# Tidying pass over the attention and MLP kernel: a renamed constants semaphore, the turn list, the fold waits of the first projection, and the slot selection for the second stage's input transposes

A Trainium2 kernel in raw Bass, reviewed for correctness before it was run.

## The reference

~~~python
import numpy as np
import jax
import jax.numpy as jnp
def _softmax(x, axis=-1):
    return jax.nn.softmax(x, axis=axis)
def _gelu(x):
    return jax.nn.gelu(x, approximate=True)
def _silu(x):
    return jax.nn.silu(x)
def _sigmoid(x):
    return jax.nn.sigmoid(x)
def _layernorm(x, axis=-1, eps=1e-05):
    m = jnp.mean(x, axis=axis, keepdims=True)
    v = jnp.var(x, axis=axis, keepdims=True)
    return (x - m) / jnp.sqrt(v + eps)
def _scatter_add(tgt, idx, src, axis=0):
    return tgt.at[idx].add(src)
def _segment_sum(src, seg, n):
    return jax.ops.segment_sum(src, seg, n)
kernel_name = 'mk_seq_postln_d1_jaxref_r4_20a0b9'
def setup_inputs(seed: int=0):
    np.random.seed(seed)
    _w = jnp.asarray
    def _L0_attn_setup():
        import jax, jax.numpy as jnp
        import numpy as np
        HIDDEN = 512
        KEY = 512
        EPS = 1e-05
        key = jax.random.key(seed)
        k1, k2, k3 = jax.random.split(key, 3)
        B, S = (4, 512)
        x = jax.random.normal(k1, (B, S, HIDDEN), dtype=jnp.float32)
        bq = 1.0 / np.sqrt(HIDDEN)
        qkv = jax.random.uniform(k2, (HIDDEN, KEY * 3), minval=-bq, maxval=bq, dtype=jnp.float32)
        bo = 1.0 / np.sqrt(KEY)
        o_proj = jax.random.uniform(k3, (KEY, HIDDEN), minval=-bo, maxval=bo, dtype=jnp.float32)
        gamma = jnp.ones((HIDDEN,), dtype=jnp.float32)
        beta = jnp.zeros((HIDDEN,), dtype=jnp.float32)
        return {'x': x, 'qkv': qkv, 'o_proj': o_proj, 'gamma': gamma, 'beta': beta}
    _L0_attn_in = _L0_attn_setup()
    def _L0_ffn_setup():
        import jax, jax.numpy as jnp
        import numpy as np
        TOP_K = 2
        key = jax.random.key(seed)
        ks = jax.random.split(key, 5)
        B, S, D, INTER, E = (4, 512, 512, 512, 8)
        x = jax.random.normal(ks[0], (B, S, D), dtype=jnp.float32)
        w1 = jax.random.normal(ks[1], (INTER, D), dtype=jnp.float32) * (1.0 / np.sqrt(D))
        w3 = jax.random.normal(ks[2], (INTER, INTER), dtype=jnp.float32) * (1.0 / np.sqrt(INTER))
        w2 = jax.random.normal(ks[3], (D, INTER), dtype=jnp.float32) * (1.0 / np.sqrt(INTER))
        wr = jax.random.normal(ks[4], (E, D), dtype=jnp.float32) * (1.0 / np.sqrt(D))
        return {'x': x, 'w1': w1, 'w3': w3, 'w2': w2, 'wr': wr}
    _L0_ffn_in = _L0_ffn_setup()
    _d = {'L0_attn_x': _L0_attn_in['x'], 'L0_attn_qkv': _L0_attn_in['qkv'], 'L0_attn_o_proj': _L0_attn_in['o_proj'], 'L0_attn_gamma': _L0_attn_in['gamma'], 'L0_attn_beta': _L0_attn_in['beta'], 'L0_ffn_w1': _L0_ffn_in['w1'], 'L0_ffn_w3': _L0_ffn_in['w3'], 'L0_ffn_w2': _L0_ffn_in['w2'], 'L0_ffn_wr': _L0_ffn_in['wr']}
    _x0 = _d['L0_attn_x']
    _d['L0_attn_x'] = jax.random.normal(jax.random.fold_in(jax.random.key(seed), 1), (4, 2048, 512), dtype=_x0.dtype)
    del _x0
    return _d
def reference(L0_attn_x, L0_attn_qkv, L0_attn_o_proj, L0_attn_gamma, L0_attn_beta, L0_ffn_w1, L0_ffn_w3, L0_ffn_w2, L0_ffn_wr):
    def _L0_attn_ref(x, qkv, o_proj, gamma, beta):
        import jax, jax.numpy as jnp
        import numpy as np
        HIDDEN = 512
        KEY = 512
        EPS = 1e-05
        residual = x
        mu = jnp.mean(x, axis=-1, keepdims=True)
        var = jnp.mean((x - mu) ** 2, axis=-1, keepdims=True)
        x_norm = (x - mu) / jnp.sqrt(var + EPS) * gamma + beta
        q = x_norm @ qkv[:, :KEY]
        k = x_norm @ qkv[:, KEY:2 * KEY]
        v = x_norm @ qkv[:, 2 * KEY:]
        scale = 1.0 / jnp.sqrt(jnp.float32(KEY))
        scores = jnp.einsum('bsk,btk->bst', q, k) * scale
        S_len = x.shape[1]
        causal = jnp.tril(jnp.ones((S_len, S_len), dtype=bool))
        scores = jnp.where(causal[None], scores, -jnp.inf)
        attn = jax.nn.softmax(scores, axis=-1)
        out = attn @ v
        out = out @ o_proj
        return out + residual
    def _L0_ffn_ref(x, w1, w3, w2, wr):
        import jax, jax.numpy as jnp
        import numpy as np
        TOP_K = 2
        B, S, D = x.shape
        xr = x.reshape(-1, D)
        route_probs = jax.nn.softmax(xr @ wr.T, axis=-1)
        routes_k, indices_k = jax.lax.top_k(route_probs, TOP_K)
        gates = routes_k / jnp.sum(routes_k, axis=-1, keepdims=True)
        h = jax.nn.silu(xr @ w1.T)
        h = jax.nn.silu(h @ w3.T)
        h = h @ w2.T
        out = jnp.zeros_like(xr)
        for k in range(TOP_K):
            out = out.at[indices_k[:, k]].add(gates[:, k:k + 1] * h)
        return out.reshape(B, S, D)
    x = L0_attn_x
    x = _layernorm(x + _L0_attn_ref(x, L0_attn_qkv, L0_attn_o_proj, L0_attn_gamma, L0_attn_beta), axis=-1)
    x = _layernorm(x + _L0_ffn_ref(x, L0_ffn_w1, L0_ffn_w3, L0_ffn_w2, L0_ffn_wr), axis=-1)
    return x
_drawn_inputs = setup_inputs
def setup_inputs(seed=0):
    import zlib
    import numpy as np
    out = dict(_drawn_inputs(seed))
    spreads = {'L0_attn_gamma': (1.0, 0.6), 'L0_attn_beta': (0.0, 0.504)}
    factors = {'L0_attn_qkv': 3.067, 'L0_attn_o_proj': 2.912, 'L0_ffn_w1': 8.0, 'L0_ffn_wr': 8.0}
    for name, (base, spread) in spreads.items():
        noise = np.random.default_rng([zlib.crc32(name.encode()), seed]).standard_normal(out[name].shape)
        drawn = base * np.exp(spread * noise) if base else spread * noise
        out[name] = jnp.asarray(drawn.astype(out[name].dtype))
    for name, factor in factors.items():
        out[name] = (out[name] * factor).astype(out[name].dtype)
    return out
~~~

## The kernel before

This version passed the check below.

Parts that the change does not touch are left out, as marked.

~~~python
from contextlib import ExitStack
import concourse.bass as bass
from concourse import mybir
from concourse.alu_op_type import AluOpType as ALU
F32 = mybir.dt.float32
F32R = mybir.dt.float32r
BF16 = mybir.dt.bfloat16
U32 = mybir.dt.uint32
ACT = mybir.ActivationFunctionType
AX = mybir.AxisListType
P = 128
D = 512
DC = D // P
EPS = 1e-5
MASKED = -3.0e38
E = 8
TOP_K = 2
DMA = 16
def attention_mlp(nc, x, wq_t, wk_t, wv_t, wo, gamma, beta, w1_t, w3_t, w2_t, wr_t, out):
    B, S = 4, x.shape[0] // 4
    TILES = S // P
    GROUP = 4
    GROUPS = TILES // GROUP
    SCALE = float(D) ** -0.5
    def chunks(t):
        return t // GROUP + 1
    def key_start(t, c):
        return GROUP * P * c - (P if c == chunks(t) - 1 and t % GROUP == 0 and t else 0)
    def width(t, c):
        return (key_start(t, c + 1) if c + 1 < chunks(t) else (t + 1) * P) - key_start(t, c)
    SLOTS = 4
    USES = TILES // SLOTS
    BEFORE = [sum(chunks(u) for u in range(t)) for t in range(TILES + 1)]
    CHUNKS = BEFORE[TILES]
    x1_scratch = nc.dram_tensor("x1_scratch", [B * S, D], F32, kind="Internal").ap()
    with ExitStack() as whole:
        def sb(name, shape, dt=F32, ctx=whole):
            return ctx.enter_context(nc.sbuf_tensor(name, shape, dt))
        def sem(name):
            return whole.enter_context(nc.semaphore(name))
        psum = whole.enter_context(nc.psum_tensor("psum", [P, 8, 512], F32))
        ident = sb("ident", [P, P])
        ident_bf = sb("ident_bf", [P, P], BF16)
        mask_bf = sb("mask_bf", [P, P], BF16)
        unused = sb("unused", [P, 1])
        minus_half = sb("minus_half", [P, 2])
        gamma_sb = sb("gamma_sb", [P, DC])
        beta_sb = sb("beta_sb", [P, DC])
# ... lines 49 to 56 left out
        stats = sb("stats", [P, 4, 6])
        meanvar = sb("meanvar", [P, 4, 2])
        eps = sb("eps", [P, 2])
        minus_one = sb("minus_one", [P, 2])
        var_eps = sb("var_eps", [P, 4])
        minus_mean = sb("minus_mean", [P, 4])
        rstd = sb("rstd", [P, 4])
        shift = sb("shift", [P, 4])
        xt_hi = sb("xt_hi", [P, DC, S], F32R, stage01)
        xt_lo = sb("xt_lo", [P, DC, S], F32R, stage01)
        affine = sb("affine", [P, 512], F32, stage01)
        tok = sb("tok", [P, SLOTS, D], F32, stage01)
        rowmax4 = sb("rowmax4", [P, 4], F32, stage01)
        rowmax = sb("rowmax", [P, 1], F32, stage01)
        bias = sb("bias", [P, 2], F32, stage01)
        sums4 = sb("sums4", [P, 2, 4], F32, stage01)
        rowsum = sb("rowsum", [P, 1], F32, stage01)
        rinv = sb("rinv", [P, 2], F32, stage01)
        setup = ExitStack()
        raw = [sb(f"raw{i}", [P, DC, D], F32, setup) for i in range(4)]
        raw_hi = [sb(f"raw_hi{i}", [P, DC, D], F32R, setup) for i in range(4)]
        raw_lo = [sb(f"raw_lo{i}", [P, DC, D], F32R, setup) for i in range(4)]
        setup.close()
        v_hi = sb("v_hi", [P, TILES, D], F32R, stage01)
        v_lo = sb("v_lo", [P, TILES, D], F32R, stage01)
        g_hi = sb("g_hi", [P, DC, GROUP * P], F32R, stage01)
        g_lo = sb("g_lo", [P, DC, GROUP * P], F32R, stage01)
        probs = sb("probs", [P, S], F32, stage01)
        pt_hi = sb("pt_hi", [P, 2, GROUP * P], F32R, stage01)
        pt_lo = sb("pt_lo", [P, 2, GROUP * P], F32R, stage01)
        stage01.close()
        TURN0 = 4
        ATTN = 6
        XBANK = 7
        consts_memset = sem("consts_memset")
        consts_ready = sem("consts_ready")
        half_ready = sem("half_ready")
        affine_loaded = sem("affine_loaded")
        PARTS = (slice(0, 1), slice(1, DC))
        weights_loaded = [[sem(f"weights_loaded{i}_{part}") for part in range(2)] for i in range(4)]
        weights_hi = sem("weights_hi")
        weights_split = sem("weights_split")
        fold_done = sem("fold_done")
        fold_hi = sem("fold_hi")
        fold_split = sem("fold_split")
        x_loaded = [sem(f"x_loaded{i}") for i in range(2)]
        x_normed = sem("x_normed")
        x_turned = sem("x_turned")
        affine_ready = sem("affine_ready")
        xt_hi_ready = sem("xt_hi_ready")
        xt_ready = sem("xt_ready")
        g_projected = sem("g_projected")
        g_hi_ready = sem("g_hi_ready")
        g_ready = sem("g_ready")
        v_projected = sem("v_projected")
        v_hi_ready = sem("v_hi_ready")
        v_ready = sem("v_ready")
        scores_ready = sem("scores_ready")
        bias_ready = sem("bias_ready")
        probs_ready = sem("probs_ready")
        probs_turned = sem("probs_turned")
        pt_hi_ready = sem("pt_hi_ready")
        pt_ready = sem("pt_ready")
        pv_done = sem("pv_done")
        res_loaded = [sem(f"res_loaded{i}") for i in range(SLOTS)]
        res_doubled = sem("res_doubled")
        attn_read = sem("attn_read")
        x1_ready = sem("x1_ready")
        x1_stored = [sem(f"x1_stored{i}") for i in range(SLOTS)]
        out_ready = sem("out_ready")
        out_stored = [sem(f"out_stored{i}") for i in range(SLOTS)]
        x_variance = sem("x_variance")
        x_rstd = sem("x_rstd")
        x_shift = sem("x_shift")
        variance_ready = sem("variance_ready")
        rstd_ready = sem("rstd_ready")
        shift_ready = sem("shift_ready")
        own = sem("own")
        PAIRS = TILES // 2
        FIRST_PAIRS = 3
        PEELED = 2
        XUNITS = 4
        def turn_bank(n):
            return TURN0 + n % 2
        TURNS = []
        for t in range(TILES):
            if t < GROUP:
                TURNS.append(("v", t))
            TURNS += [("v", t + 1 + j) for j in range(GROUP) if t % GROUP == GROUP - 1 and t + 1 < TILES]
            TURNS += [("p", t, c) for c in range(chunks(t))]
        def turn_use(t, c):
            return TURNS.index(("p", t, c))
        def v_use(tile):
            return TURNS.index(("v", tile))
        NG = B * S // (GROUP * P)
        stage2 = ExitStack()
        whole.enter_context(stage2)
        x1_in = sb("x1_in", [P, 2, GROUP, D], F32, stage2)
        x1t_hi = sb("x1t_hi", [P, DC, GROUP * P], F32R, stage2)
        x1t_lo = sb("x1t_lo", [P, DC, GROUP * P], F32R, stage2)
        h1_hi = sb("h1_hi", [P, DC, GROUP * P], F32R, stage2)
        h1_lo = sb("h1_lo", [P, DC, GROUP * P], F32R, stage2)
        wr_s = sb("wr_s", [P, DC, P], F32R, stage2)
        gates_s = sb("gates_s", [P, GROUP, P], F32R, stage2)
        h2_hi = sb("h2_hi", [P, 2, D], F32R, stage2)
        h2_lo = sb("h2_lo", [P, 2, D], F32R, stage2)
        wr_raw = sb("wr_raw", [P, DC, E], F32, stage2)
        taken = 2 * GROUP * D + 4 * DC * GROUP * P + DC * P + GROUP * P + 4 * D + DC * E
        sb("not_yet_free", [P, 2 * DC * S - taken + (1 + SLOTS) * D + 64], F32, stage2)
        act_f = sb("act_f", [P, 2, D], F32, stage2)
        logits_t = sb("logits_t", [P, GROUP * P], F32, stage2)
        fold_rows = sb("fold_rows", [P, P], F32, stage2)
        expert_f = sb("expert_f", [P, GROUP, E], F32, stage2)
        euler = sb("euler", [P, GROUP, E], F32, stage2)
        logits = sb("logits", [P, GROUP, E], F32, stage2)
        lmax = sb("lmax", [P, GROUP], F32, stage2)
        shifted = sb("shifted", [P, GROUP, E], F32, stage2)
        expo = sb("expo", [P, GROUP, E], F32, stage2)
        esum = sb("esum", [P, GROUP], F32, stage2)
        erec = sb("erec", [P, GROUP], F32, stage2)
        route = sb("route", [P, GROUP, E], F32, stage2)
        best = sb("best", [P, GROUP, 8], F32, stage2)
        best_at = sb("best_at", [P, GROUP, 8], U32, stage2)
        best_at_f = sb("best_at_f", [P, GROUP, 8], F32, stage2)
        chosen = sb("chosen", [P, TOP_K, GROUP, E], F32, stage2)
# ... lines 182 to 195 left out
        LOGIT = 4
        LOGIT_T = 5
        ACC = 7
        FINAL = 6
# ... lines 200 to 210 left out
        wr_split = sem("wr_split")
        x1_loaded = [sem(f"x1_loaded{i}") for i in range(2)]
        x1_turned = sem("x1_turned")
        x1t_hi_ready = sem("x1t_hi_ready")
# ... lines 215 to 239 left out
        def fold_bank(n):
            return n if n < 7 else 3
        def h2_bank(n):
            return (n + 2) % 4
        def split_product(pe, bank, ws, w_lo, ms, m_lo_, first, last, n=512):
            o = psum[:, bank, 0:n]
            pe.matmul(o, ws, ms, start=first, stop=False, skip_group_check=True)
            pe.matmul(o, w_lo, ms, start=False, stop=False, skip_group_check=True)
            return pe.matmul(o, ws, m_lo_, start=False, stop=last, skip_group_check=True)
        block = whole.enter_context(nc.Block())
        start_at_one = [*out_stored, out_ready, shift_ready, xt_ready, affine_ready, probs_turned, pv_done, probs_ready, pt_ready,
                        attn_read, h2_ready, h1_hi_ready, h2_hi_ready, logits_copied]
        @block.sync
        def _(sp):
# ... lines 254 to 269 left out
            def tile(b, t, before=True):
                slot = t % SLOTS
                sp.wait_ge(out_stored[slot], 1 + (b * USES + t // SLOTS) * DMA)
                sp.dma_start(tok[:, slot, :], x[bass.ds(b * S + t * P, P), :]).then_inc(res_loaded[slot], DMA)
                if t >= 2:
                    store_x1(b, t - 2)
# ... lines 276 to 284 left out
                for t in range(3, TILES):
                    tile(b, t)
                for t in range(3):
                    tile(b + 1, t)
            for t in range(3, TILES):
                tile(B - 1, t)
            for t in range(TILES - 2, TILES):
                store_x1(B - 1, t)
            for t in range(TILES - 3, TILES - 1):
                store_out(B - 1, t)
            for i in range(SLOTS):
                sp.wait_ge(x1_stored[i], B * USES * DMA)
            sp.wait_ge(pv_done, 1 + B * CHUNKS)
            sp.dma_start(w2_sb[:], w2_t.rearrange("(c p) n -> p c n", p=P)).then_inc(w2_loaded, DMA)
            sp.dma_start(rows[:], x1_scratch[0:E, :]).then_inc(rows_loaded, DMA)
            with sp.Fori(1, NG // 2) as h:
                for s in range(2):
                    sp.wait_ge(x1_turned, (2 * h - 1 + s) * DC)
                    sp.dma_start(x1_in[:, s], x1_scratch[bass.ds((2 * h + s) * 512, 512), :].rearrange("(t p) d -> p t d", p=P)).then_inc(x1_loaded[s], DMA)
            store_out(B - 1, TILES - 1)
            sp.wait_ge(rows_ready, 1)
            for i in range(SLOTS):
                sp.wait_ge(out_stored[i], 1 + B * USES * DMA)
            sp.dma_start(out[0:E, :], rows_out[:]).then_inc(rows_stored, DMA)
            sp.wait_ge(rows_stored, DMA)
        @block.gpsimd
        def _(pool):
            pool.memset(ident[:], 0.0).then_inc(consts_memset, 1)
            pool.memset(ident_bf[:], 0.0).then_inc(consts_memset, 1)
            pool.memset(mask_bf[:], 0.0).then_inc(consts_memset, 1)
            pool.wait_ge(consts_memset, 3)
            for m in (ident, ident_bf):
                pool.affine_select(out=m[:], in_=m[:], compare_op=ALU.not_equal, fill=1.0, base=0,
                                   pattern=[[-1, P]], channel_multiplier=1).then_inc(consts_ready, 1)
            pool.affine_select(out=mask_bf[:], in_=mask_bf[:], compare_op=ALU.is_ge, fill=MASKED, base=0,
                               pattern=[[-1, P]], channel_multiplier=1).then_inc(consts_ready, 1)
            pool.memset(minus_half[:], -0.5).then_inc(half_ready, 1)
            pool.memset(minus_one[:], -1.0).then_inc(half_ready, 1)
            pool.memset(eps[:], EPS).then_inc(half_ready, 1)
            pool.wait_ge(half_ready, 3)
            def scale_and_shift(a, z, rooted, roots_before, done):
                o = slice(0, z - a)
                pool.tensor_tensor(var_eps[:, a:z], meanvar[:, a:z, 1], eps[:, o], ALU.add).then_inc(rooted, 1)
                pool.tensor_tensor(minus_mean[:, a:z], meanvar[:, a:z, 0], minus_one[:, o], ALU.mult).then_inc(rooted, 1)
                pool.wait_ge(rooted, roots_before + 2)
                pool.tensor_tensor(rstd[:, a:z], var_eps[:, a:z], minus_half[:, o], ALU.pow).then_inc(rooted, 1)
                pool.wait_ge(rooted, roots_before + 3)
                pool.tensor_tensor(shift[:, a:z], minus_mean[:, a:z], rstd[:, a:z], ALU.mult).then_inc(done, 1)
            def norm_x(b, pair):
                n = b * PAIRS + pair
                pool.wait_ge(x_variance, n + 1)
                scale_and_shift(2, 4, x_rstd, n * 3, x_shift)
            def norm_behind(b, t, a=0, z=2):
                n = b * TILES + t
                pool.wait_ge(variance_ready, n + 1)
                if z == 2:
                    pool.wait_ge(out_ready, 1 + n - 1)
                scale_and_shift(a, z, rstd_ready, n * 3, shift_ready)
            def tile(b, t, last=False, before=True):
                g, k = t // GROUP, t % GROUP
                pool.wait_ge(res_loaded[t % SLOTS], (b * USES + t // SLOTS + 1) * DMA)
                y = tok[:, t % SLOTS, :]
                pool.tensor_tensor(y, y, y, ALU.add).then_inc(res_doubled, 1)
                if k == 3 and g + 2 < GROUPS:
                    norm_x(b, 2 * (g + 2))
                if k == 3 and g + 2 == GROUPS and not last:
                    norm_x(b + 1, 0)
                if t:
                    norm_behind(b, t - 1, z=2 if before or t > 1 else 1)
                elif before:
                    norm_behind(b - 1, TILES - 1)
                if t == TILES - 1 and not last:
                    norm_x(b + 1, 2)
                if k == 0 and g + 1 < GROUPS:
                    norm_x(b, 2 * (g + 1) + 1)
                if t == TILES - 2 and not last:
# ... lines 361 to 397 left out
            pool.wait_ge(rows_variance, 1)
            pool.tensor_tensor(rrstd[:], rvar_eps[:], minus_half[0:E, 0:1], ALU.pow).then_inc(rows_rstd, 1)
        @block.scalar
        def _(act):
# ... lines 402 to 410 left out
            def load_x(b, pair):
                for slot in range(2):
                    act.dma_start(xin[:, slot, :], x[bass.ds(b * S + (2 * pair + slot) * P, P), :]).then_inc(x_loaded[slot], DMA)
            def turn_x(b, g, u, more=True):
                n = g * XUNITS + u
# ... lines 416 to 422 left out
                if u % 2 == 1 and more:
                    if n // 2 + 1 < TILES // 2:
                        load_x(b, n // 2 + 1)
                    else:
                        load_x(b + 1, 0)
            def project_g(b, g):
                for j in range(DC):
                    act.wait_ge(g_projected, b * (GROUPS * DC) + g * DC + j + 1)
                    act.activation(g_hi[:, j, :], psum[:, j, :], ACT.Copy).then_inc(g_hi_ready, 1)
            def normalise(slot, o, y):
                return act.activation(o, y, ACT.Identity, bias=shift[:, slot:slot + 1], scale=rstd[:, slot:slot + 1])
            def norm_x(b, pair):
                act.wait_ge(x_shift, b * PAIRS + pair + 1)
                normalise(2, xin[:, 0, :], xin[:, 0, :])
                normalise(3, xin[:, 1, :], xin[:, 1, :]).then_inc(x_normed, 1)
            def norm_behind(b, t, slots=(0, 1)):
# ... lines 439 to 442 left out
                if 1 in slots:
                    slot = (t - 1) % SLOTS
                    act.wait_ge(x1_stored[slot], (b * USES + (t - 1) // SLOTS + 1) * DMA)
                    y = tok[:, slot, :]
                    normalise(1, y, y).then_inc(out_ready, 1)
            def project_v(b, tile):
# ... lines 449 to 479 left out
            def tile(b, t, last=False, before=True):
                g, k = t // GROUP, t % GROUP
                more = g + 1 < GROUPS
                n_next = chunks(t + 1) if t + 1 < TILES else 0
                turn_probs(b, t, 0)
                if more and k == 0:
# ... lines 486 to 519 left out
                if t and not (t == TILES - 1 and not last):
                    norm_behind(b, t - 1, (0, 1) if before or t > 1 else (0,))
                if t == TILES - 2 and not last:
                    norm_x(b + 1, 1)
# ... lines 524 to 541 left out
                if last and t == TILES - 2:
# ... lines 543 to 545 left out
                    for i in range(2):
                        act.dma_start(x1_in[:, i], x1_scratch[i * 512:(i + 1) * 512, :].rearrange("(t p) d -> p t d", p=P)).then_inc(x1_loaded[i], DMA)
                    act.dma_start(wr_raw[:], wr_t.rearrange("(c p) n -> p c n", p=P)).then_inc(wr_loaded, DMA)
            def batch(b, last):
# ... lines 550 to 578 left out
            batch(B - 1, True)
            def turn_x1(i, c):
                act.wait_ge(x1_turned, i * DC + c + 1)
                act.activation(x1t_hi[:, c, :], psum[:, c, :], ACT.Copy).then_inc(x1t_hi_ready, 1)
# ... lines 583 to 585 left out
            def group(i, last):
                for n in range(DC):
                    act.wait_ge(h1_product, i * 4 + n + 1)
                    if n < 2:
                        act.wait_ge(h2_ready, 1 + i * 4)
                    else:
                        act.wait_ge(h1_ready, i * 4 + n - 1)
                    silu(n, n, h1_hi[:, n, :], h1_hi_ready)
                if not last:
                    turn_x1(i + 1, 0)
                    turn_x1(i + 1, 1)
                for n in range(GROUP):
                    if n == 3 and not last:
                        turn_x1(i + 1, 2)
                        turn_x1(i + 1, 3)
                    act.wait_ge(h2_product, i * 4 + n + 1)
                    if n < 2:
                        act.wait_ge(h1_ready, i * 4 + 3 + n)
                    else:
                        act.wait_ge(h2_ready, 1 + i * 4 + n - 1)
                        act.wait_ge(gated, i * 4 + n)
                    silu(h2_bank(n), n, h2_hi[:, n % 2, :], h2_hi_ready)
            for c in range(DC):
                turn_x1(0, c)
            norm_behind(B - 1, TILES - 1)
            with act.Fori(0, NG - 1) as i:
# ... lines 612 to 620 left out
        def _(dve):
# ... lines 622 to 629 left out
            def fold_to_lo(pair):
                hi, lo = ((m_hi, m_lo), (wvo_hi, wvo_lo))[pair]
                for n in range(pair * DC, (pair + 1) * DC):
                    dve.wait_ge(fold_hi, n + 1)
                    dve.tensor_tensor(lo[:, n % DC, :], psum[:, fold_bank(n), :], hi[:, n % DC, :], ALU.subtract).then_inc(fold_split, 1)
            FIRST_OWN = FIRST_PAIRS + 1 + 8
            OWN = PAIRS + TILES + TILES * 3 + (TILES - GROUP)
# ... lines 637 to 677 left out
            def chunk_max(b, t, c):
                dve.wait_ge(scores_ready, b * CHUNKS + BEFORE[t] + c + 1)
                return dve.tensor_reduce((rowmax if chunks(t) == 1 else rowmax4)[:, c:c + 1], psum[:, c, 0:width(t, c)], AX.X, ALU.max)
            def row_bias(b, t):
                mine(chunk_max(b, t, chunks(t) - 1))
# ... lines 683 to 707 left out
            def tile(b, t, last=False, before=True):
# ... lines 709 to 735 left out
                if t:
                    norm_behind(b, t - 1, z=2 if before or t > 1 else 1)
                elif before:
                    norm_behind(b - 1, TILES - 1)
# ... lines 740 to 766 left out
            def batch(b, last):
# ... lines 768 to 771 left out
                if last:
# ... lines 773 to 775 left out
                    last_own[0] = count[0]
                else:
                    row_bias(b + 1, 0)
                    norm_x(b + 1, 2)
# ... lines 780 to 818 left out
            ROUTE = 15
            def group(i, last):
# ... lines 821 to 825 left out
                def spread(a):
                    return a.unsqueeze(2).to_broadcast([P, GROUP, E])
                def split_x1(c):
                    dve.wait_ge(x1t_hi_ready, (i + 1) * DC + c + 1)
# ... lines 830 to 894 left out
            dve.bn_aggr(rmeanvar[:], rstats[:]).then_inc(rown, 1)
            dve.wait_ge(rown, done + 3)
            dve.tensor_scalar(rvar_eps[:], rmeanvar[:, 1:2], EPS, None, ALU.add).then_inc(rows_variance, 1)
            dve.wait_ge(rows_rstd, 1)
            dve.tensor_scalar(rows_out[:], rows[:], rmeanvar[:, 0:1], rrstd[:], ALU.subtract, ALU.mult).then_inc(rows_ready, 1)
        @block.tensor
        def _(pe):
            def fold_weights(pair, chunks_):
                a, w = 2 * pair, 2 * pair + 1
                for c in chunks_:
                    pe.wait_ge(weights_split, pair * 2 * DC + 2 * c + 2)
                    for n in range(DC):
                        if pair == 1 and c == 0 and n == DC - 1:
                            pe.wait_ge(fold_split, DC)
                        rows_at = slice(n * P, (n + 1) * P)
                        last = split_product(pe, fold_bank(pair * DC + n), raw_hi[a][:, c, rows_at], raw_lo[a][:, c, rows_at],
                                             raw_hi[w][:, c, :], raw_lo[w][:, c, :], c == 0, c == DC - 1)
                        if c == DC - 1:
                            last.then_inc(fold_done, 1)
            def turn_x(b, g, u):
                n = g * XUNITS + u
                if u % 2 == 0:
                    pe.wait_ge(x_normed, b * (TILES // 2) + n // 2 + 1)
                pe.wait_ge(affine_ready, 1 + b * (GROUPS * XUNITS) + n)
                for k in range(2):
                    c = 2 * (u % 2) + k
                    for tile in range(2):
                        at = 256 * k + P * tile
                        last = pe.transpose(psum[:, XBANK, at:at + P], xin[:, tile, c * P:(c + 1) * P], ident[:])
                last.then_inc(x_turned, 1)
            def project_g(b, g, first=False):
                pe.wait_ge(probs_ready, 1 + b * CHUNKS + BEFORE[GROUP * g])
                at = slice(GROUP * g * P, GROUP * (g + 1) * P)
                for half in range(2):
                    pe.wait_ge(xt_ready, 1 + b * (GROUPS * XUNITS) + g * XUNITS + 3 + half)
                    for j in range(DC):
                        if first and g == 0 and half == 0 and j in (0, DC - 1):
                            pe.wait_ge(fold_split, (j // (DC - 1) + 1) * DC)
                        cols = slice(j * P, (j + 1) * P)
                        for c in (2 * half, 2 * half + 1):
                            last = split_product(pe, j, m_hi[:, c, cols], m_lo[:, c, cols],
                                                 xt_hi[:, c, at], xt_lo[:, c, at], c == 0, c == DC - 1)
                        if half == 1:
                            last.then_inc(g_projected, 1)
            def project_v(b, tile):
                n = v_use(tile)
                free_turn_bank(b, n)
                at = slice(tile * P, (tile + 1) * P)
                for c in range(DC):
                    last = split_product(pe, turn_bank(n), xt_hi[:, c, at], xt_lo[:, c, at],
                                         wvo_hi[:, c, :], wvo_lo[:, c, :], c == 0, c == DC - 1)
                last.then_inc(v_projected, 1)
            def free_turn_bank(b, n):
                if n < 2:
                    pe.wait_ge(pt_ready, 1 + b * CHUNKS)
                elif TURNS[n - 2][0] == "v":
                    pe.wait_ge(v_ready, b * TILES + TURNS[n - 2][1] + 1)
                else:
                    _, t, c = TURNS[n - 2]
                    pe.wait_ge(pt_ready, 1 + b * CHUNKS + BEFORE[t] + c + 1)
            def score(b, t, c):
                pe.wait_ge(probs_ready, 1 + b * CHUNKS + (min(BEFORE[t - 1] + c + 1, BEFORE[t]) if t else 0))
                w = width(t, c)
                q = slice(t % GROUP * P, (t % GROUP + 1) * P)
                keys = slice(key_start(t, c), key_start(t, c) + w)
                for k in range(DC):
                    if c == 0 and t % GROUP == 0:
                        pe.wait_ge(g_ready, b * (GROUPS * DC) + (t // GROUP) * DC + k + 1)
                    last = split_product(pe, c, g_hi[:, k, q], g_lo[:, k, q], xt_hi[:, k, keys], xt_lo[:, k, keys],
                                         k == 0, k == DC - 1, w)
                    if k == 0 and c == chunks(t) - 1:
                        pe.matmul(psum[:, c, w - P:w], ident_bf[:], mask_bf[:], start=False, stop=False, skip_group_check=True)
                last.then_inc(scores_ready, 1)
            def turn_probs(b, t, c):
# ... lines 969 to 971 left out
                for k in range(width(t, c) // P):
                    last = pe.transpose(psum[:, turn_bank(n), k * P:(k + 1) * P],
                                        probs[:, key_start(t, c) + k * P:key_start(t, c) + (k + 1) * P], ident[:])
                last.then_inc(probs_turned, 1)
            def attend(b, t, c):
                n = BEFORE[t] + c
                if c == 0:
                    pe.wait_ge(attn_read, 1 + b * TILES + t)
                    if t < GROUP or t % GROUP == 0:
                        pe.wait_ge(v_ready, b * TILES + (t + 1 if t < GROUP else t + GROUP))
                pe.wait_ge(pt_ready, 1 + b * CHUNKS + n + 1)
                blocks = width(t, c) // P
# ... lines 984 to 1017 left out
                    if c == 1 and t == TILES - 1 and not last:
                        turn_x(b + 1, 0, 3)
                    attend(b, t, c)
                    if c == 1 and t == TILES - 1 and not last:
                        project_g(b + 1, 0)
                    if c == 2 and t == TILES - 1 and not last:
                        score(b + 1, 0, 0)
                if more and k == 2:
                    project_v(b, GROUP * (g + 1))
                    project_g(b, g + 1)
                    for j in range(1, GROUP):
                        project_v(b, GROUP * (g + 1) + j)
            def batch(b, last):
                for t in range(PEELED, TILES):
                    tile(b, t, last)
                if not last:
                    project_v(b + 1, 0)
                    for t in range(PEELED):
                        tile(b + 1, t)
            pe.wait_ge(consts_ready, 3)
            turn_x(0, 0, 0)
            fold_weights(0, range(1))
            turn_x(0, 0, 1)
            fold_weights(0, range(1, DC))
            turn_x(0, 0, 2)
            fold_weights(1, range(1))
            turn_x(0, 0, 3)
            fold_weights(1, range(1, DC))
            project_g(0, 0, first=True)
            score(0, 0, 0)
            project_v(0, 0)
            for t in range(PEELED):
                tile(0, t, before=False)
            with pe.Fori(0, B - 1) as b:
                batch(b, False)
            batch(B - 1, True)
            def turn_x1(i, c):
                for t in range(GROUP):
                    last = pe.transpose(psum[:, c, t * P:(t + 1) * P], slot_of(i)[:, t, c * P:(c + 1) * P], ident[:])
                last.then_inc(x1_turned, 1)
            slot = [0]
            def slot_of(i):
                return x1_in[:, slot[0]]
            def gate(i, n, before=False):
                if n == 0:
                    pe.wait_ge(gates_ready, 2 * i + 2)
                pe.wait_ge(h2_ready, 1 + i * 4 + (0 if before else n + 1))
                pe.matmul(psum[:, ACC, :], gates_s[:, n, :], h2_hi[:, n % 2, :], start=False, stop=False, skip_group_check=True)
                pe.matmul(psum[:, ACC, :], gates_s[:, n, :], h2_lo[:, n % 2, :], start=False, stop=False, skip_group_check=True).then_inc(gated, 1)
            def group(i, last_group, parity):
                pe.wait_ge(logits_copied, 1 + i)
                for c in range(DC):
                    pe.wait_ge(x1t_ready, i * DC + c + 1)
                    pe.matmul(psum[:, LOGIT, :], wr_s[:, c, :], x1t_hi[:, c, :], start=(c == 0), stop=False)
                    last = pe.matmul(psum[:, LOGIT, :], wr_s[:, c, :], x1t_lo[:, c, :], start=False, stop=(c == DC - 1))
                last.then_inc(logits_product, 1)
                for n in range(DC):
                    if n < 2:
                        pe.wait_ge(h2_hi_ready, 1 + i * 4 - 1 + n)
                    cols = slice(n * P, (n + 1) * P)
                    for c in range(DC):
                        last = split_product(pe, n, w1_hi[:, c, cols], w1_lo[:, c, cols], x1t_hi[:, c, :], x1t_lo[:, c, :], c == 0, c == DC - 1)
                    last.then_inc(h1_product, 1)
                    if n == 0:
                        gate(i, 3, before=True)
                        pe.wait_ge(logits_copied, 1 + i + 1)
                        for t in range(GROUP):
                            last = pe.transpose(psum[:, LOGIT_T, t * P:(t + 1) * P], logits_t[:, t * P:(t + 1) * P], ident[:])
                        last.then_inc(logits_turned, 1)
                if not last_group:
                    slot[0] = 1 - parity
                    pe.wait_ge(x1_loaded[slot[0]], loads(i, parity))
                    for c in range(2):
                        pe.wait_ge(h1_hi_ready, 1 + i * 4 + c + 1)
                        turn_x1(i + 1, c)
                for n in range(GROUP):
                    if n == 0:
                        pe.wait_ge(h1_hi_ready, 1 + i * 4 + 3)
                    if n == 2 and not last_group:
                        pe.wait_ge(x1t_ready, (i + 1) * DC + 2)
                    at = slice(n * P, (n + 1) * P)
                    for c in range(DC):
                        if n == 0:
                            pe.wait_ge(h1_ready, i * 4 + c + 1)
                        if n >= 2 and c == 1:
                            gate(i, n - 2)
                        last = split_product(pe, h2_bank(n), h1_hi[:, c, at], h1_lo[:, c, at], w3_hi[:, c, :], w3_lo[:, c, :], c == 0, c == DC - 1)
                    last.then_inc(h2_product, 1)
                    if n == 2 and not last_group:
                        for c in (2, 3):
                            pe.wait_ge(h2_hi_ready, 1 + i * 4 + c - 1)
                            turn_x1(i + 1, c)
                gate(i, 2)
            pe.wait_ge(x1_loaded[0], DMA)
            pe.wait_ge(probs_ready, 1 + B * CHUNKS)
            for c in range(DC):
                turn_x1(0, c)
            pe.wait_ge(zeros_ready, 4)
            pe.matmul(psum[:, ACC, :], gates_s[:, 0, :], h2_hi[:, 0, :], start=True, stop=False, skip_group_check=True)
            pe.wait_ge(fold_ready, 1)
            pe.wait_ge(wr_split, 1)
            pe.wait_ge(w13_split, 2 * DC)
            with pe.Fori(0, NG // 2 - 1) as h:
                for parity in range(2):
                    def loads(i, parity_):
                        return h * DMA + (1 + parity_) * DMA
                    group(2 * h + parity, False, parity)
            def loads(i, parity_):
                return (NG // 2) * DMA
            group(NG - 2, False, 0)
            group(NG - 1, True, 1)
            gate(NG - 1, 3)
            pe.drain().then_inc(acc_done, 1)
            pe.wait_ge(acc_copied, 1)
            pe.wait_ge(h2_hi_ready, 1 + NG * 4)
            for c in range(DC):
                pe.matmul(psum[:, c, 0:P], acc_sb[:, c * P:(c + 1) * P], fold_rows[:], start=True, stop=True).then_inc(acc_turned, 1)
            pe.wait_ge(w2_loaded, DMA)
            for c in range(DC):
                pe.wait_ge(acc_t_ready, c + 1)
                last = pe.matmul(psum[:, FINAL, :], acc_t[:, c, :], w2_sb[:, c, :], start=(c == 0), stop=(c == DC - 1))
            last.then_inc(rows_product, 1)
def kernel(L0_attn_x, L0_attn_qkv, L0_attn_o_proj, L0_attn_gamma, L0_attn_beta, L0_ffn_w1, L0_ffn_w3, L0_ffn_w2, L0_ffn_wr):
    import numpy as np
    import concourse.bacc as bacc
    from concourse.bass_utils import run_bass_kernel_spmd
    x = np.asarray(L0_attn_x)
    qkv = np.asarray(L0_attn_qkv)
    arrays = {
        "x": x.reshape(-1, D),
        "wq_t": qkv[:, 0:D].T,
        "wk_t": qkv[:, D:2 * D].T,
        "wv_t": qkv[:, 2 * D:3 * D].T,
        "wo": np.asarray(L0_attn_o_proj),
        "gamma": np.asarray(L0_attn_gamma).reshape(DC, P).T,
        "beta": np.asarray(L0_attn_beta).reshape(DC, P).T,
        "w1_t": np.asarray(L0_ffn_w1).T,
        "w3_t": np.asarray(L0_ffn_w3).T,
        "w2_t": np.asarray(L0_ffn_w2).T,
        "wr_t": np.asarray(L0_ffn_wr).T,
    }
    arrays = {f"in_{k}": np.ascontiguousarray(a) for k, a in arrays.items()}
    nc = bacc.Bacc("TRN2", target_bir_lowering=False, num_devices=1)
    args = [nc.dram_tensor(k, a.shape, mybir.dt.from_np(a.dtype), kind="ExternalInput").ap() for k, a in arrays.items()]
    out = nc.dram_tensor("out_dram", arrays["in_x"].shape, F32, kind="ExternalOutput").ap()
    attention_mlp(nc, *args, out)
    r = run_bass_kernel_spmd(nc, [arrays], core_ids=[0])
    return r.results[0]["out_dram"].reshape(x.shape)
~~~

## The change

The pass makes the hand-synchronised kernel easier to read while leaving its instruction streams as they were. The semaphore for the three small Pool constants gets a name that covers all three, and the turn list and fold waits are written as plain conditionals. In the second stage, the input slot becomes an argument of `turn_x1` in place of a mutable cell that `group` updates. `loads` drops an index it never used.

~~~diff
--- before.py
+++ after.py
@@ -89,9 +89,9 @@
         ATTN = 6
         XBANK = 7
         consts_memset = sem("consts_memset")
         consts_ready = sem("consts_ready")
-        half_ready = sem("half_ready")
+        small_consts_ready = sem("small_consts_ready")
         affine_loaded = sem("affine_loaded")
         PARTS = (slice(0, 1), slice(1, DC))
         weights_loaded = [[sem(f"weights_loaded{i}_{part}") for part in range(2)] for i in range(4)]
         weights_hi = sem("weights_hi")
@@ -141,9 +141,10 @@
         TURNS = []
         for t in range(TILES):
             if t < GROUP:
                 TURNS.append(("v", t))
-            TURNS += [("v", t + 1 + j) for j in range(GROUP) if t % GROUP == GROUP - 1 and t + 1 < TILES]
+            if t % GROUP == GROUP - 1 and t + 1 < TILES:
+                TURNS += [("v", t + 1 + j) for j in range(GROUP)]
             TURNS += [("p", t, c) for c in range(chunks(t))]
         def turn_use(t, c):
             return TURNS.index(("p", t, c))
         def v_use(tile):
@@ -317,12 +318,12 @@
                 pool.affine_select(out=m[:], in_=m[:], compare_op=ALU.not_equal, fill=1.0, base=0,
                                    pattern=[[-1, P]], channel_multiplier=1).then_inc(consts_ready, 1)
             pool.affine_select(out=mask_bf[:], in_=mask_bf[:], compare_op=ALU.is_ge, fill=MASKED, base=0,
                                pattern=[[-1, P]], channel_multiplier=1).then_inc(consts_ready, 1)
-            pool.memset(minus_half[:], -0.5).then_inc(half_ready, 1)
-            pool.memset(minus_one[:], -1.0).then_inc(half_ready, 1)
-            pool.memset(eps[:], EPS).then_inc(half_ready, 1)
-            pool.wait_ge(half_ready, 3)
+            pool.memset(minus_half[:], -0.5).then_inc(small_consts_ready, 1)
+            pool.memset(minus_one[:], -1.0).then_inc(small_consts_ready, 1)
+            pool.memset(eps[:], EPS).then_inc(small_consts_ready, 1)
+            pool.wait_ge(small_consts_ready, 3)
             def scale_and_shift(a, z, rooted, roots_before, done):
                 o = slice(0, z - a)
                 pool.tensor_tensor(var_eps[:, a:z], meanvar[:, a:z, 1], eps[:, o], ALU.add).then_inc(rooted, 1)
                 pool.tensor_tensor(minus_mean[:, a:z], meanvar[:, a:z, 0], minus_one[:, o], ALU.mult).then_inc(rooted, 1)
@@ -927,10 +928,10 @@
                 at = slice(GROUP * g * P, GROUP * (g + 1) * P)
                 for half in range(2):
                     pe.wait_ge(xt_ready, 1 + b * (GROUPS * XUNITS) + g * XUNITS + 3 + half)
                     for j in range(DC):
-                        if first and g == 0 and half == 0 and j in (0, DC - 1):
-                            pe.wait_ge(fold_split, (j // (DC - 1) + 1) * DC)
+                        if first and half == 0 and j in (0, DC - 1):
+                            pe.wait_ge(fold_split, (1 if j == 0 else 2) * DC)
                         cols = slice(j * P, (j + 1) * P)
                         for c in (2 * half, 2 * half + 1):
                             last = split_product(pe, j, m_hi[:, c, cols], m_lo[:, c, cols],
                                                  xt_hi[:, c, at], xt_lo[:, c, at], c == 0, c == DC - 1)
@@ -1050,15 +1051,12 @@
                 tile(0, t, before=False)
             with pe.Fori(0, B - 1) as b:
                 batch(b, False)
             batch(B - 1, True)
-            def turn_x1(i, c):
+            def turn_x1(slot, c):
                 for t in range(GROUP):
-                    last = pe.transpose(psum[:, c, t * P:(t + 1) * P], slot_of(i)[:, t, c * P:(c + 1) * P], ident[:])
+                    last = pe.transpose(psum[:, c, t * P:(t + 1) * P], x1_in[:, slot, t, c * P:(c + 1) * P], ident[:])
                 last.then_inc(x1_turned, 1)
-            slot = [0]
-            def slot_of(i):
-                return x1_in[:, slot[0]]
             def gate(i, n, before=False):
                 if n == 0:
                     pe.wait_ge(gates_ready, 2 * i + 2)
                 pe.wait_ge(h2_ready, 1 + i * 4 + (0 if before else n + 1))
@@ -1084,13 +1082,12 @@
                         for t in range(GROUP):
                             last = pe.transpose(psum[:, LOGIT_T, t * P:(t + 1) * P], logits_t[:, t * P:(t + 1) * P], ident[:])
                         last.then_inc(logits_turned, 1)
                 if not last_group:
-                    slot[0] = 1 - parity
-                    pe.wait_ge(x1_loaded[slot[0]], loads(i, parity))
+                    pe.wait_ge(x1_loaded[1 - parity], loads(parity))
                     for c in range(2):
                         pe.wait_ge(h1_hi_ready, 1 + i * 4 + c + 1)
-                        turn_x1(i + 1, c)
+                        turn_x1(1 - parity, c)
                 for n in range(GROUP):
                     if n == 0:
                         pe.wait_ge(h1_hi_ready, 1 + i * 4 + 3)
                     if n == 2 and not last_group:
@@ -1105,9 +1102,9 @@
                     last.then_inc(h2_product, 1)
                     if n == 2 and not last_group:
                         for c in (2, 3):
                             pe.wait_ge(h2_hi_ready, 1 + i * 4 + c - 1)
-                            turn_x1(i + 1, c)
+                            turn_x1(1 - parity, c)
                 gate(i, 2)
             pe.wait_ge(x1_loaded[0], DMA)
             pe.wait_ge(probs_ready, 1 + B * CHUNKS)
             for c in range(DC):
@@ -1118,12 +1115,12 @@
             pe.wait_ge(wr_split, 1)
             pe.wait_ge(w13_split, 2 * DC)
             with pe.Fori(0, NG // 2 - 1) as h:
                 for parity in range(2):
-                    def loads(i, parity_):
+                    def loads(parity_):
                         return h * DMA + (1 + parity_) * DMA
                     group(2 * h + parity, False, parity)
-            def loads(i, parity_):
+            def loads(parity_):
                 return (NG // 2) * DMA
             group(NG - 2, False, 0)
             group(NG - 1, True, 1)
             gate(NG - 1, 3)
~~~

## The check

The check is the build for the chip, then a run in the instruction-level simulator with its race detector on. The run must end, and the outputs must be finite and agree with the reference within bounds. The ways it can end:

A. it passes
B. a data race: two accesses to the same memory (SBUF, PSUM or DRAM) that nothing orders, a PSUM bank conflict among them
C. a semaphore race: a wait that different increments can meet, or an increment or clear that is not ordered with a wait and can change what the wait sees
D. deadlock or hang: instructions wait on each other for ever, whether the build finds the cycle, the simulator stops, or the run times out
E. NaN or inf turns up in an output or on the way
F. wrong values: finite, but they differ from the reference by more than the check allows
G. a read of memory that was never written or still holds another tile's data, or an access out of bounds
H. the build refuses the kernel: no space, an operand or instruction that the hardware rules do not allow, or a check of the builder such as low-precision accumulation
I. the chip stops the program with an error

## The review, before the run

The shapes give S = 2048, TILES = 16, GROUPS = 4, CHUNKS = 40 and NG = 16. The previous version passed, so the question is whether any emitted instruction, operand or wait value differs.

**Slot of `x1_in` in the PE transposes (least trusted place).** Before, `slot[0]` started at 0 and `group` set it to `1 - parity` before its two transpose sites.
- The prologue still calls `turn_x1(0, c)`. That 0 used to be a group index and is now a slot, and group 0 lives in slot 0.
- Both sites in `group` now pass `1 - parity`. Each sits under `not last_group`, the first directly and the second through `n == 2 and not last_group`.
- `parity` is a Python integer at every call: 0 and 1 in the loop, 0 for `group(NG - 2, False, 0)`. The final group transposes nothing from `x1_in`.
- `x1_in[:, slot, t, c * P:(c + 1) * P]` names the same [128, 128] block as the chained indexing did. The tensor is [P, 2, GROUP, D], so the indices fit.
- ACT's own `turn_x1(i, c)` is a separate local function and keeps its group index.

**`x1_loaded` waits.**
- In the loop, h runs 0 to 6. Parity 0 waits for slot 1 at 16(h+1), and parity 1 waits for slot 0 at 16(h+2).
- ACT loads each slot once, and SP loads each slot for its h = 1 to 7, so each slot ends at 128. The tail waits for (NG // 2) * 16 = 128 on slot 1.
- `loads` is looked up in the enclosing function when `group` runs. It is defined inside the loop before the first call and redefined before the tail. Both definitions and the only call now take one argument.

**Slot reuse.** SP reloads after `(2 * h - 1 + s) * DC` on `x1_turned`. For h = 1, s = 0 that is 4, the prologue's four transposes of slot 0. For s = 1 it is 8, which group 0's transposes of slot 1 complete. For h = 7, s = 0 it is 52, when group 12 has left slot 0. The total remains 4 + 15·4 = 64.

**Turn list.** The old comprehension filter did not depend on j, so moving it to an outer `if` keeps order and length. Tiles 0–3 each add their own V entry. Tiles 3, 7 and 11 add the next four before their probability entries, and tile 15 adds none. That is 16 + 40 = 56 entries, so `v_use`, `turn_use` and the two-bank alternation do not move.

**Fold waits in `project_g`.**
- `first=True` appears only in `project_g(0, 0, first=True)` among the visible calls, so dropping `g == 0` removes nothing.
- The old expression gave 1·DC at j = 0 and 2·DC at j = 3. The new one gives the same 4 and 8.
- The 8 matters because `fold_bank(7)` is 3. DVE still reads bank 3 in `fold_to_lo(1)` until `fold_split` reaches 8. PE writing it early would be the bank and quadrant collision the Trainium skill's PSUM page describes. The wait still precedes j = 3's first matmul.

**Renamed semaphore.** It is created at the same position, so the semaphore count is unchanged. The three memsets raise it to 3 and Pool waits for 3 before using `eps`, `minus_one` or `minus_half`. It is not in `start_at_one`. The remaining risk is a use of `half_ready` in an omitted part, which would be a name error at build. All visible readers of these constants are on Pool, behind that wait, so another engine has no evident reason to wait on it.

**Leftover names.** `slot_of` and the PE list `slot` were defined after the attention code and used only in `turn_x1` and `group`, both shown. No stale reference remains there.

**Unchanged.** Buffers, allocation, dtypes, matmul start flags and the `split_product` order are untouched, so numerics, PSUM accumulation and uninitialised reads stay as in the passing version.

Chances: A 95%, B 0.5%, C 0.5%, D 0.7%, E 0.2%, F 0.6%, G 0.3%, H 2%, I 0.2%.

Forecast: A

## The result

The version passed the check.

## Which parts matter

Each of these was run through the same check:

- the change without its part at lines 1054 to 1060 (from `def turn_x1(i, c):`) of the kernel before: failed with a data race ("RaceCondition: Single-core race (core 0) / READ(x1_in) without proper synchronization with prior op WRITE(x1_in) that updates x1_loaded0 to 32, but this READ only waited on x1_loaded0 >= 16. The prior op is SDMA packets on HWDGE queue of SP (qSPDynamicHW) engines 0,1,2,3,4,5,6,7,8,9,10,11,12,13,14,15 (#203 on engine 0). / Prior Instruction I-485 :  SP DMACopy out=[dt.float32@x1_in_set:[[4096, 128], [512, 4], [1, 512]], R64[SP_bcreg0_lo:SP_bcreg0_hi]] in=[dt.float32@x1_scratch_set:R[SP_tmp_483][[512, 128], [65536, 4], [1, 512]], R64[SP_bcreg0_lo:SP_bcreg0")

## Why

The change is meant to emit the same instructions from tidier source. The places below are where a different operand or wait value could have come out.

**Slot of `x1_in` in the PE transposes.** Before the change, `group` set the slot with `slot[0] = 1 - parity`, and `turn_x1` read it back through `slot_of(i)`. Now the slot is an argument: `x1_in[:, slot, t, c * P:(c + 1) * P]`. Three edits have to agree: the definition, the removed assignment, and the calls `turn_x1(1 - parity, c)`. The prologue's `turn_x1(0, c)` needs no edit, because group 0 lies in slot 0.

The run without the part at lines 1054 to 1060 shows what half of this costs. The old definition still reads `slot[0]`, but nothing updates it any more, so every transpose in `turn_x1` reads slot 0.

Follow `group(0, False, 0)`, which is h = 0, parity 0. PE waits with `pe.wait_ge(x1_loaded[1 - parity], loads(parity))`, so on slot 1 at 16, and then reads slot 0. Its only wait on `x1_loaded[0]` so far is the prologue's `pe.wait_ge(x1_loaded[0], DMA)`.

SP's first reload of slot 0 (h = 1, s = 0) waits for `x1_turned` at (2 − 1 + 0)·4 = 4, which the prologue's four `turn_x1` calls supply. That reload raises `x1_loaded0` from 16 to 32 and may run while group 0 reads slot 0. The detector reports this pair: a read that "only waited on x1_loaded0 >= 16" against a write that "updates x1_loaded0 to 32". The prologue's own reads cannot be the racing ones, since SP's wait for 4 comes after them. Group 1's reads cannot be either, since PE first waits for slot 0 at 32.

In the full change the slot waited on and the slot read are both `1 - parity`. The reuse side holds too. SP's wait `(2 * h - 1 + s) * DC` is 8 for slot 1 at h = 1, which is reached only when group 0 has turned all four column chunks of slot 1.

**Load counts.** `loads(parity)` gives 16(h + 1) on slot 1 for parity 0 and 16(h + 2) on slot 0 for parity 1, with h from 0 to 6. ACT loads each slot once and SP seven times, so each semaphore ends at 128. The tail waits for (NG // 2)·16 = 128. Had one `loads` kept its old two-argument form, the call would have failed while the kernel was being traced (not run).

**Fold waits.** The old `(j // (DC - 1) + 1) * DC` gives 4 at j = 0 and 8 at j = 3; `(1 if j == 0 else 2) * DC` gives the same. The 8 guards bank 3: `fold_bank(7)` is 3, and DVE subtracts from that bank until `fold_split` reaches 8. A wait of 4 there could let PE overwrite bank 3 under DVE's read, unless an order in the omitted lines prevents it (not run). Dropping `g == 0` is harmless in the calls printed, because the only one with `first=True` is `project_g(0, 0, first=True)`.

**Turn list.** The comprehension's condition did not involve j, so an outer `if` leaves 16 V entries and 40 probability entries in the same order. An entry moved past the probability entries could change which bank `turn_bank` gives or what `free_turn_bank` waits for (not run).

**Renamed semaphore.** Three memsets raise `small_consts_ready` to 3 and Pool waits for 3. An old name left in an omitted line that is executed would have stopped the build. The pass rules that out.

Only the new definition of `turn_x1` was left out in a run of its own. For the other parts the pass and the arithmetic agree, but no run isolates them, and no listing of emitted instructions shows that the two versions match exactly.

## On a chip

The check ends in a simulator, so agreement with the reference on a chip remains open, for instance where ScalarE's functions come from table fits: the Trainium skill's page on ScalarE activation LUTs gives measured `exp` errors of up to 165 ULP for inputs in [1, 2). Whether the simulator models those fits is not shown.

## The review in hindsight

The forecast was right. The deciding step was the one it called the least trusted place: it noted that the prologue's 0 "used to be a group index and is now a slot, and group 0 lives in slot 0", and that both sites in `group` "now pass `1 - parity`". It then listed the slot that each wait on `x1_loaded` names, which is the same `1 - parity`. The run with the old definition put back failed on exactly this buffer, so the attention went to a place that carries weight.

The SP reload arithmetic was also right. Its value of 4 for h = 1, s = 0 explains the failing run: slot 0 is open to reloading once the prologue has turned it, so a read of the wrong slot in group 0 can meet a load in flight. The review did not spell out that consequence, but it did not need it for the forecast.

The remaining risk it named, a use of `half_ready` in an omitted line, was fairly stated and is answered by the build.

## What to carry to other kernels

When a helper's hidden state becomes an argument, check the definition, every call and the removed assignment as one unit, and watch for an argument that keeps its place but changes meaning, as a group index that becomes a slot. For a double buffer, confirm that the slot a wait names is the slot the next instruction reads. Then count when the other side may refill that slot: here a half-applied edit showed up as a data race, because the wrong slot was already free for reloading.
